# A change to a kernel

A Trainium2 kernel in raw Bass. Each change is traced through the code before it is run; then its result is given, and at the end why.

## The inputs

From the reference program:

~~~python
kernel_name = 'mk_seq_preln_d1_jaxref_r8_d2fe36'
~~~

The reference program's inputs, by name, type and shape:

~~~text
L0_attn_x: float32 [32, 256, 128]
L0_attn_norm_weight: float32 [128]
L0_attn_w_qkv: float32 [3072, 128]
L0_attn_w_out: float32 [128, 1024]
L0_attn_persist_mem: float32 [16, 4, 64]
L0_ffn_wf: float32 [128, 128]
L0_ffn_uf: float32 [128, 128]
L0_ffn_bf: float32 [128]
L0_ffn_wi: float32 [128, 128]
L0_ffn_ui: float32 [128, 128]
L0_ffn_bi: float32 [128]
L0_ffn_wc: float32 [128, 128]
L0_ffn_uc: float32 [128, 128]
L0_ffn_bc: float32 [128]
L0_ffn_wo: float32 [128, 128]
L0_ffn_uo: float32 [128, 128]
L0_ffn_bo: float32 [128]
L0_ffn_in_c: float32 [128]
~~~

## The kernel

This version passes the check below. Parts that the changes do not touch are left out, as marked.

~~~python
import concourse.bass as bass
from concourse import mybir
from contextlib import ExitStack
NB, NT, D = 32, 256, 128
NH, DH, NPM = 16, 64, 4
DI = NH * DH
P = 128
NPAIR = NH // 2
QT = NT // P
NKEY = NT + NPM
NEND = NKEY - 2 * P
Q1 = P - NPM
QE = NT - NEND
SCOL = NT + (NT - Q1)
CHUNKS = [(0, 0, 0), (1, Q1, NT)]
SW0 = P + NPM
KE = NPAIR // 2 * NEND
WS = 64.0
RS = 256.0
LOWEST = -3e38
EPS_LN = 1e-5
# ... lines 22 to 28 stand in the diff
        out[name] = (at, at + n)
        at += n
    return out, at
def wait(eng, sem, count):
    if isinstance(count, int) and count <= 0:
        return
    eng.wait_ge(sem, count)
def build(nc, x, x_last, w_qkv_t, w_out_t, norm_w, pm_k, pm_v, ffn_w, ffn_b, bo_row, consts_f32, consts_cast,
# ... lines 37 to 41 left out
    C32, _ = const_slices(CONSTS_F32)
    CS, NCONST = const_slices(CONSTS_CAST)
    ctx = ExitStack()
    with ctx:
        def sb(name, shape, dt):
            return ctx.enter_context(nc.sbuf_tensor(name, shape, dt))
        def sem(name):
            return ctx.enter_context(nc.semaphore(name))
        x_sb = sb("x_sb", [P, NB, QT * D], f32)
# ... lines 51 to 54 left out
        pre = sb("pre", [P, NB, QT * D], f32)
        pre_f = pre[:, :, :].rearrange("p b n -> p (b n)")
        w_raw = pre_f[:, 0:3 * DI]
        f_raw = pre_f[:, 3 * DI:3 * DI + 8 * P]
        c_raw = pre_f[:, 3 * DI + 8 * P:3 * DI + 8 * P + NCONST]
        assert 3 * DI + 8 * P + NCONST <= NB * QT * D
        w_hi = sb("w_hi", [P, 3 * DI], f16)
        w_lo = sb("w_lo", [P, 3 * DI], f16)
        f_hi = sb("f_hi", [P, 8, P], f16)
        f_lo = sb("f_lo", [P, 8, P], f16)
        wo_sb = sb("wo_sb", [P, NPAIR, D], f32)
        cos = sb("cos", [P, 2 * NT], f32)
        sin = sb("sin", [P, 2 * NT], f32)
        ident_f = sb("ident_f", [P, P], f32)
        ident_b = sb("ident_b", [P, P], bf16)
        mask_q = sb("mask_q", [P, SW0 + NKEY], bf16)
        mask_end = sb("mask_end", [P, KE], bf16)
# ... lines 72 to 77 stand in the diff
        nw = sb("nw", [P, 1], f32)
        bo_sb = sb("bo_sb", [1, D], f32)
        bo_one = sb("bo_one", [1, P], f32)
# ... lines 81 to 105 left out
        linv = sb("linv", [P, NT], f32)
# ... lines 107 to 111 left out
        xn = sb("xn", [P, QT * D], f32)
        xt_hi = sb("xt_hi", [P, NT], f16)
        xt_lo = sb("xt_lo", [P, NT], f16)
        th = sb("th", [P, GATES, NT], f32)
# ... lines 116 to 118 left out
        c_hi = sb("c_hi", [P, NT], f16)
        c_lo = sb("c_lo", [P, NT], f16)
        cf = sb("cf", [P, QT * D], f32)
        linv_dram = nc.dram_tensor("linv_scratch", [2, 32, 2, NT], f32, kind="Internal").ap()
        v_end_dram = nc.dram_tensor("v_end_scratch", [P, DI], f32, kind="Internal").ap()
        bank = [ctx.enter_context(nc.psum_tensor(f"bank{i}", [P, 512], f32)) for i in range(2)]
        ps_proj, ps_work = bank
        ps_st = ctx.enter_context(nc.psum_tensor("bank_st", [P, 2, 512], f32))
        ps_sm = ctx.enter_context(nc.psum_tensor("bank_sm", [P, 2, 512], f32))
# ... lines 128 to 149 stand in the diff
            return t[:, b, :] if isinstance(b, int) else t[:, bass.ds(b, 1), :].rearrange("p o n -> p (o n)")
        def at3s(t, b, lo, hi):
            return t[:, b, lo:hi] if isinstance(b, int) else t[:, bass.ds(b, 1), lo:hi].rearrange("p o n -> p (o n)")
        def real(b):
            return not isinstance(b, int) or 0 <= b < NB
        def iterations(eng, body):
# ... lines 156 to 167 stand in the diff
            def const_f32(t, name):
                return sp.dma_start(t, consts_f32[:, C32[name][0]:C32[name][1]])
            def load_x(i):
                lo, hi = XCH[i], XCH[i + 1]
                sp.dma_start(x_sb[:, lo:hi, :].rearrange("p b (q d) -> p b q d", q=QT),
                             x_d[:, lo:hi, :, :]).then_inc(ld_x[i], 16)
            sp.dma_start(x_end[:, :], x_last).then_inc(S["ld_end"], 16)
            load_x(0)
            const_f32(ident_f[:, :], "ident").then_inc(S["ld_ident"], 16)
            sp.dma_start(nw[:, :], norm_w).then_inc(S["ld_ident"], 16)
            sp.dma_start(bias_raw[:, :], ffn_b).then_inc(S["ld_ident"], 16)
            const_f32(cos[:, :], "cos").then_inc(S["ld_rope"], 16)
            const_f32(sin[:, :], "sin").then_inc(S["ld_rope"], 16)
            sp.dma_start(c_raw, consts_cast).then_inc(S["ld_c"], 16)
            sp.dma_start(pmk_raw[:, :], pm_k).then_inc(S["ld_small"], 16)
            sp.dma_start(bo_sb[:, :], bo_row).then_inc(S["ld_small"], 16)
# ... lines 184 to 193 stand in the diff
                wait(sp, S["rope_sum"], NPAIR * j + s - 1)
                sp.sem_inc(S["sp_tick"], 1)
                for i in range(2):
                    sp.dma_start(rope_c[i::2, s % 2, :], rope_b[1 - i::2, s % 2, :]).then_inc(swapped[s % 2], 16)
            def store_linv(cj):
                sp.wait_ge(S["linv_done"], cj + 1)
                sp.sem_inc(S["sp_tick"], 1)
                for b in range(2):
                    sp.dma_start(linv_dram[:, :, b, :], linv[OWN[b], :]).then_inc(S["linv_stored"], 16)
            def spread_linv(cj):
                sp.wait_ge(S["linv_stored"], 32 * (cj + 1))
                sp.sem_inc(S["sp_tick"], 1)
                wait(sp, S["norm_done"], 4 * cj)
                sp.sem_inc(S["sp_tick"], 1)
# ... lines 208 to 212 left out
            def tails(bj, half):
                col = half * DI // 2
                sp.wait_ge(S["v_done"], 4 * bj + 2 * half + 1)
                sp.sem_inc(S["sp_tick"], 1)
                sp.dma_start(v_sb[0:NPM, 0, col:col + DI // 2], pm_v[:, col:col + DI // 2]).then_inc(v_pm[half], 16)
                wait(sp, S["pv_ready"], NPAIR * (bj - 1) + 4 * half + 4)
                sp.sem_inc(S["sp_tick"], 1)
                if isinstance(bj, int) and bj == 0 and half == 0:
                    sp.wait_ge(S["ve_stored"], 16)
                    sp.wait_ge(S["casts_pool"], 11)
                rows = slice(NEND * bj, NEND * bj + NEND) if isinstance(bj, int) else bass.ds(bj * NEND, NEND)
                sp.dma_start(v_end[32 * half:32 * half + KE, col:col + DI // 2],
                             v_end_dram[rows, col:col + DI // 2].unsqueeze(0).to_broadcast([4, NEND, DI // 2])
                             ).then_inc(v_ended[half], 16)
# ... lines 227 to 254 stand in the diff
            G.memset(expo[:, :], -0.5).then_inc(S["casts_pool"], 1)
            G.memset(top[:, :, :, :], 0.0).then_inc(S["casts_pool"], 1)
            G.memset(h_hi[:, :, 0:NPM], 0.0).then_inc(S["casts_pool"], 1)
            G.memset(h_lo[:, :, 0:NPM], 0.0).then_inc(S["casts_pool"], 1)
            G.memset(bo_one[:, :], WS).then_inc(S["casts_pool"], 1)
            G.memset(eps[:, :], EPS_LN).then_inc(S["casts_pool"], 1)
            G.memset(one_e2[:, :], 1.0 + EPS_RMS).then_inc(S["casts_pool"], 1)
            G.memset(e1_e2[:, :], EPS_LN * EPS_RMS).then_inc(S["casts_pool"], 1)
# ... lines 263 to 296 left out
            def body(j, p):
                a, b, c = real(j), real(j - 1), real(j - 2)
                for s in range(NPAIR):
# ... lines 300 to 304 left out
                        rstd(j - 2)
                    if b:
                        causal(j - 1, s)
# ... lines 308 to 331 stand in the diff
                A.activation(h_hi[:, par, NPM:NKEY], ps_work[:, 0:NT], ACT.Copy, scale=nw[:, :]).then_inc(S["h_hi_done"], 1)
            h_high(0, 0)
            act.wait_ge(S["end_tr"], 1)
            A.activation(h_end[:, 0, :], ps_sum[:, 0:P], ACT.Copy, scale=nw[:, :]).then_inc(S["end_hi"], 1)
            act.wait_ge(S["ld_wv"], 16)
            cast(A.activation(w_hi[:, 2 * DI:3 * DI], w_raw[:, 2 * DI:3 * DI], ACT.Copy, scale=WS))
            act.wait_ge(S["ld_c"], 16)
            def const(name):
                return c_raw[:, CS[name][0]:CS[name][1]]
            cast(A.copy(sel_shift[:, :, :], const("sel_shift").unsqueeze(2).to_broadcast([P, NPAIR, P])))
            cast(A.copy(sel_end[:, :, :], const("sel_shift").unsqueeze(2).to_broadcast([P, NPAIR, NEND])))
            cast(A.copy(ident_b[:, :], const("ident")))
            cast(A.copy(mask_q[:, :], const("mask_q")))
            act.wait_ge(S["ld_small"], 64)
# ... lines 346 to 357 stand in the diff
                    A.activation(raw[:, 1, 2 * u:2 * u + 2, :].rearrange("p c n -> p (c n)"), (ps_pv, ps_sum)[u][:, :],
                                 ACT.Copy, scale=1.0 / WS).then_inc(S["ve_copied"], 1)
            def hi(j, s):
                act.wait_ge(S["rope_sum"], NPAIR * j + s + 1)
                wait(act, S["sm_ready"], NPAIR * (j - 1) + s + 1)
                A.activation(qk_h[:, s, :].rearrange("p (u n) -> p u n", u=2)[:, :, 0:NT],
                             qk[:, s, :].rearrange("p (u n) -> p u n", u=2)[:, :, 0:NT], ACT.Copy).then_inc(S["hi_done"], 1)
# ... lines 365 to 384 left out
            def raw_copy(bj, par, s):
# ... lines 386 to 388 left out
                if isinstance(bj, int) and bj == 1 and s == 0:
                    act.wait_ge(S["ve_stored"], 16)
                A.activation(raw[:, par, s, :], ps_pv[:, 0:NT], ACT.Copy, scale=1.0 / RS).then_inc(S["raw_done"], 1)
            def value_copy(bj, m):
                kc, col = m % 2, m // 2 * 512
                act.wait_ge(S["v_ready"], 4 * bj + m + 1)
# ... lines 395 to 400 stand in the diff
                    act.wait_ge(S["state_done"], dj + 1)
                    A.activation(th[:, 0, :], ps_work[:, 0:NT], ACT.Tanh, bias=bias_half[:, 0:1], scale=0.5 / WS)
                    A.activation(th[:, 1, :], ps_work[:, NT:2 * NT], ACT.Tanh, bias=bias_half[:, 1:2],
                                 scale=0.5 / WS).then_inc(S["gate_read"], 1)
                else:
                    A.activation(th[:, 2, :], ps_work[:, 0:NT], ACT.Tanh, bias=bias_raw[:, 2:3], scale=1.0 / WS)
                    A.activation(at3(pre, dj), ps_work[:, NT:2 * NT], ACT.Copy).then_inc(S["gate_read"], 1)
# ... lines 408 to 414 stand in the diff
                    if s == 3 and b:
                        copy_top(j - 1, 1)
                    if s == 7 and a:
# ... lines 418 to 424 stand in the diff
                    if s == 5 and real(j + 1):
                        h_high(j + 1, 1 - p)
                    if s == 6 and a:
# ... lines 428 to 440 left out
                    if s == 0 and c:
                        raw_copy(j - 2, p, NPAIR - 1)
                    if s >= 1 and b:
# ... lines 444 to 463 stand in the diff
            chain = [0]
            def link(ins):
                chain[0] += 1
                ins.then_inc(S["dve_pro"], 1)
                dve.wait_ge(S["dve_pro"], chain[0])
            def hold():
                V.sem_inc(S["dve_tick"], 1)
            def moments(src, mv, n):
                for q in range(n):
                    last = V.bn_aggr(mv[:, q, :], src[:, q, :])
                return last
            def normalise(q, src):
                return V.tensor_scalar(xn0[:, q * D:(q + 1) * D], src, sh_mv[:, q, 0:1], sh_r[:, q:q + 1],
                                       ALU.subtract, ALU.mult)
            def h_low(b, par):
                dve.wait_ge(S["h_hi_done"], b + 1)
                V.scalar_tensor_tensor(h_lo[:, par, NPM:NKEY], ps_work[:, 0:NT], nw[:, :], h_hi[:, par, NPM:NKEY],
                                       ALU.mult, ALU.subtract).then_inc(S["h_lo_done"], 1)
            dve.wait_ge(S["ld_end"], 16)
            V.bn_stats(sh[:, QT, :], x_end[:, :])
            dve.wait_ge(ld_x[0], 16)
# ... lines 485 to 509 stand in the diff
                                           ALU.subtract).then_inc(S["casts_dve"], 1)
                link(V.memset(c2[:, :], 2.0))
                link(V.tensor_scalar(c2[:, :], c2[:, :], bias_raw[:, 3:4], None, ALU.mult))
                link(V.tensor_copy(c_hi[:, :], c2[:, :]))
                V.tensor_tensor(c_lo[:, :], c2[:, :], c_hi[:, :], ALU.subtract).then_inc(S["state_done"], 1)
# ... lines 515 to 531 left out
            def end_sum(bj):
                dve.wait_ge(S["end_exp"], 2 * bj + 2)
                wait(dve, S["sum_ready"], 4 * bj)
                V.tensor_reduce(prob_end_sum[0:64, :, :], prob_end[0:64, :, :, :].rearrange("p e s q -> p e q s"), AX.X,
                                ALU.add).then_inc(S["end_summed"], 1)
            def invert(cj):
                dve.wait_ge(S["sum_ready"], 4 * cj + 4)
# ... lines 539 to 549 stand in the diff
                V.tensor_tensor(at3(x_sb, cj), ps_sum[:, NT:2 * NT], at3(x_sb, cj), ALU.add).then_inc(S["x1_done"], 1)
                dve.wait_ge(S["x1_done"], cj + 1)
                hold()
                V.bn_stats(sx[:, 0, :], at3s(x_sb, cj, 0, D))
                V.bn_stats(sx[:, 1, :], at3s(x_sb, cj, D, 2 * D)).then_inc(S["dve_c"], 1)
                dve.wait_ge(S["dve_c"], cj + 1)
                hold()
                moments(sx, sx_mv, QT).then_inc(S["sx_done"], 1)
            def second_norm(cj):
                dve.wait_ge(S["sx_rstd"], cj + 1)
                wait(dve, S["xt_ready"], cj)
                for q in range(QT):
                    last = V.tensor_scalar(xn[:, q * D:(q + 1) * D], at3s(x_sb, cj, q * D, (q + 1) * D),
# ... lines 563 to 572 stand in the diff
                dve.wait_ge(S["dve_h"], n)
                hold()
                moments(sh, sh_mv, QT).then_inc(S["h_stats"], 1)
            def first_norm(n):
                dve.wait_ge(S["h_rstd"], n + 1)
                dve.wait_ge(S["h_tr"], n)
                for q in range(QT):
                    last = normalise(q, at3s(x_sb, n, q * D, (q + 1) * D))
# ... lines 581 to 587 stand in the diff
                    V.scalar_tensor_tensor(ga[:, :], th[:, 0, :], 1.0, c2[:, :], ALU.add, ALU.mult).then_inc(S["dve_s"], 1)
                    V.scalar_tensor_tensor(gb[:, :], th[:, 1, :], 1.0, th[:, 2, :], ALU.add, ALU.mult).then_inc(S["dve_s"], 1)
                elif part == 1:
                    dve.wait_ge(S["dve_s"], 4 * dj + 2)
                    V.scalar_tensor_tensor(c2[:, :], ga[:, :], 0.5, gb[:, :], ALU.mult, ALU.add).then_inc(S["dve_s"], 1)
                elif part == 2:
                    dve.wait_ge(S["dve_s"], 4 * dj + 3)
                    V.tensor_copy(c_hi[:, :], c2[:, :]).then_inc(S["dve_s"], 1)
                else:
                    dve.wait_ge(S["dve_s"], 4 * dj + 4)
                    V.tensor_tensor(c_lo[:, :], c2[:, :], c_hi[:, :], ALU.subtract).then_inc(S["state_done"], 1)
            def body(j, p):
                a, b, c, d, n = real(j), real(j - 1), real(j - 2), real(j - 3), real(j + 1)
                for s in range(NPAIR):
# ... lines 602 to 609 stand in the diff
                        xt_low(j - 3)
                    if s == 5 and n:
                        h_low(j + 1, 1 - p)
# ... lines 613 to 616 left out
                    if s == 0 and n:
                        first_stats(j + 1)
                    if s == 1 and c:
# ... lines 620 to 630 stand in the diff
                        state(j - 3, 2)
                    if s == 6 and b:
                        end_sum(j - 1)
                    if s == 6 and c:
                        residual(j - 2)
                    if s == 6 and d:
                        state(j - 3, 3)
# ... lines 638 to 652 stand in the diff
            pe.wait_ge(S["ld_ident"], 48)
            def transpose_x(j):
                pe.wait_ge(S["h_xn"], j + 1)
                wait(pe, S["v_done"], 4 * (j - 2) + 4)
                for q in range(QT):
                    last = T.transpose(ps_work[:, q * P:(q + 1) * P], xn0[:, q * D:(q + 1) * D], ident_f[:, :])
                last.then_inc(S["h_tr"], 1)
            transpose_x(0)
            pe.wait_ge(S["end_xn"], 1)
# ... lines 662 to 671 stand in the diff
                                        W[q][:, 2 * DI + u * 512:2 * DI + u * 512 + 512], start=(i == 0), stop=(i == 2))
                    last.then_inc(S["ve_ready"], 1)
# ... lines 674 to 679 stand in the diff
                    for i, (p, q) in enumerate(SPLIT):
                        last = T.matmul(ps_proj[:, u * NT:(u + 1) * NT], W[q][:, col:col + P], H[p][:, par, NPM:NKEY],
                                        start=(i == 0), stop=(i == 2))
                last.then_inc(S["qk_proj"], 1)
            def values(bj, par, m):
                if m == 0 and real(bj + 1):
# ... lines 686 to 691 left out
                for i, (p, q) in enumerate(SPLIT):
                    last = T.matmul(ps_work[:, :], H[p][:, par, kc * P:kc * P + P], W[q][:, col:col + 512],
                                    start=(i == 0), stop=(i == 2))
                last.then_inc(S["v_ready"], 1)
            def scores_for_max(j, s):
# ... lines 697 to 702 left out
                for q, c0, n in ((0, 0, SW0), (1, SW0, NKEY)):
                    for e in range(2):
                        last = T.matmul(ps_sm[:, e, c0:c0 + n], qk_h[OWN[e], s, q * P:(q + 1) * P], qk_h[OWN[e], s, NT:NT + n],
                                        start=True, stop=True)
                last.then_inc(S["sm_ready"], 1)
            def transpose_top(j, half):
                pe.wait_ge(S["max_done"], NPAIR * j + 4 * half + 4)
                for q in range(QT):
                    last = T.transpose(ps_sm[:, 0, q * P:(q + 1) * P], top[:, half, q, :], ident_f[:, :])
                last.then_inc(S["top_tr"], 1)
            def scores_t(bj, s):
# ... lines 714 to 721 left out
                for kc, q0, c0 in CHUNKS:
# ... lines 723 to 725 left out
                    for e in range(2):
                        last = T.matmul(ps_st[:, e, c0:c0 + NT - q0], sel_shift[OWN[e], s, :],
                                        top_t[OWN[e], s // 4, q0:NT], start=False, stop=True)
                if s % 4 == 0:
                    half = s // 4
                    pe.wait_ge(S["k_end_done"], 2 * bj + half + 1)
                    T.sem_inc(S["pe_tick"], 1)
# ... lines 733 to 740 left out
                    for e in range(2):
                        last = T.matmul(out_end[e], ident_b[OWN[e], 64 * e:64 * e + KE], mask_end[OWN[e], :],
                                        start=False, stop=True)
                last.then_inc(S["st_ready"], 1)
            def attend(bj, s):
# ... lines 746 to 758 left out
                for e in range(2):
                    col = (2 * s + e) * DH
                    last = T.matmul(ps_pv[OWN[e], QE:NT], v_end[:, col:col + DH], prob_end[:, e, s, :],
                                    start=False, stop=True)
                last.then_inc(S["pv_ready"], 1)
            def sums(bj, g):
# ... lines 765 to 768 left out
                for kc, q0, c0 in CHUNKS:
                    for r in range(4):
                        slot = (2 * g + r // 2) % 4
                        last = T.matmul(ps_sum[32 * r:32 * r + 32, q0:NT], ones_sum[:, g, :],
                                        prob[:, slot, r % 2, c0:c0 + NT - q0],
                                        start=(g == 0 and kc == 0), stop=False, skip_group_check=True)
                if g == 3:
                    pe.wait_ge(S["end_summed"], bj + 1)
                    for e in range(2):
                        last = T.matmul(ps_sum[:, QE:NT], ones_end[:, e, :], prob_end_sum[:, e, :],
                                        start=False, stop=(e == 1), skip_group_check=True)
                last.then_inc(S["sum_ready"], 1)
            def project_out(cj, par, n):
                pe.wait_ge(S["norm_done"], 4 * cj + n + 1)
                alone = isinstance(cj, int) and cj == NB - 1
                for s in (2 * n, 2 * n + 1):
                    for q in range(QT):
                        last = T.matmul(ps_sum[:, NT + q * D:NT + (q + 1) * D], raw[:, par, s, q * P:(q + 1) * P], wo_sb[:, s, :],
                                        start=(alone and s == 0 and q == 0), stop=(s == NPAIR - 1 and q == QT - 1),
                                        skip_group_check=True)
                if n == 3:
                    last.then_inc(S["y_ready"], 1)
            def transpose_xn(j, cj):
                pe.wait_ge(S["xn_ready"], cj + 1)
                if real(j - 1):
                    pe.wait_ge(S["v_done"], 4 * (j - 1) + 2)
                elif real(j - 2):
                    pe.wait_ge(S["v_done"], 4 * (j - 2) + 4)
# ... lines 797 to 804 stand in the diff
                    pe.wait_ge(S["xt_lo_done"], dj + 1)
                    pe.wait_ge(S["state_done"], dj + 1)
                else:
                    pe.wait_ge(S["gate_read"], 2 * dj + 1)
                for g in ((0, 1), (2,))[part]:
                    o = ps_work[:, (g % 2) * NT:(g % 2) * NT + NT]
                    for i, (p, q) in enumerate(SPLIT):
                        T.matmul(o, FW[q][:, g, :], X[p][:, :], start=(i == 0), stop=False)
                    for i, (p, q) in enumerate(SPLIT):
                        last = T.matmul(o, FW[q][:, 4 + g, :], C[p][:, :], start=False, stop=(i == 2))
                if part == 1:
                    for t in range(QT):
                        for i, (p, q) in enumerate(SPLIT):
                            last = T.matmul(ps_work[:, NT + t * D:NT + (t + 1) * D], X[p][:, t * P:(t + 1) * P],
                                            FW[q][:, 3, :], start=(i == 0), stop=(i == 2))
                last.then_inc(S["gate_ready"], 1)
            def body(j, p):
                a, b, c, d = real(j), real(j - 1), real(j - 2), real(j - 3)
                for s in range(NPAIR):
                    if s == 3 and b:
                        transpose_top(j - 1, 1)
                    if s == 7 and a:
# ... lines 827 to 836 stand in the diff
                        transpose_x(j + 1)
                    if s == 6 and a:
# ... lines 839 to 856 left out
                    if s in (2, 4, 7) and b:
                        sums(j - 1, (2, 4, 7).index(s))
# ... lines 859 to 874 stand in the diff
    for consts in (CONSTS_F32, CONSTS_CAST):
        cols, n = const_slices(consts)
        packed.append((cols, np.zeros((P, n), np.float32)))
    def put(name, a):
        for cols, c in packed:
            if name in cols:
                c[:a.shape[0], cols[name][0]:cols[name][1]] = a
# ... lines 882 to 886 left out
    both = np.array([DH ** -0.5, 1.0], np.float32) / np.float32(WS)
    put("cos", np.concatenate([np.tile(np.cos(ang), (2, 1)) * f for f in both], axis=1))
    put("sin", np.concatenate([np.tile(np.sin(ang) * sign, (2, 1)) * f for f in both], axis=1))
# ... lines 890 to 898 left out
    mask = np.zeros((P, n))
    mask[0:n] = mask[64:64 + n] = np.where(own, 0.0, -1e30)
    put("mask_end", mask)
    shift, ones_end = np.zeros((P, NPAIR)), np.zeros((P, 2, P))
    for h in range(NH):
        s, e = h // 2, h % 2
        shift[64 * e + s, s] = -1.0
# ... lines 906 to 911 stand in the diff
        ones[:, g, g::4] = 1.0 / RS
    put("ones_sum", ones.reshape(P, -1))
    return [c for _, c in packed]
def kernel(**inputs):
    import numpy as np
# ... lines 917 to 944 left out
~~~

## The check

Each version is built for the chip and then run in the instruction-level simulator with its race detector on. The run must end, and the outputs must be finite and agree with the reference within bounds. A version can fail by a data race, a semaphore race, a deadlock, NaN or inf, wrong values, a read of memory that it has not written, or a refusal by the build. The simulator fills memory that was never written with NaN and refuses most reads of bytes that still belong to an earlier tile.

## Change 1, to the kernel above

~~~diff
--- before.py
+++ after.py
@@ -22,7 +22,8 @@
 EPS_RMS = 1.1920928955078125e-07
 GATES = 3
 CONSTS_F32 = [("ident", P), ("cos", 2 * NT), ("sin", 2 * NT), ("ones_sum", 4 * 32), ("ones_end", 2 * P)]
-CONSTS_CAST = [("sel_shift", NPAIR), ("ident", P), ("mask_q", SW0 + NKEY), ("mask_end", NPAIR // 2 * NEND)]
+CONSTS_CAST = [("sel_shift", NPAIR), ("ident", P), ("mask_q", SW0 + NKEY), ("mask_end", NPAIR // 2 * NEND),
+               ("sel_lin", NH)]
 def const_slices(consts):
     at, out = 0, {}
     for name, n in consts:
@@ -72,6 +73,7 @@
         sel_shift = sb("sel_shift", [P, NPAIR, P], bf16)
         sel_end = sb("sel_end", [P, NPAIR, NEND], bf16)
         ones_sum = sb("ones_sum", [P, 4, 32], f32)
+        sel_lin = sb("sel_lin", [P, NH, DH], f32)
         ones_end = sb("ones_end", [P, 2, P], f32)
         bias_raw = sb("bias_raw", [P, 4], f32)
         bias_half = sb("bias_half", [P, 2], f32)
@@ -128,22 +130,24 @@
         ps_pv = ctx.enter_context(nc.psum_tensor("bank_pv", [P, 512], f32))
         ps_sum = ctx.enter_context(nc.psum_tensor("bank_sum", [P, 512], f32))
         S = {n: sem(n) for n in (
-            "sp_tick pe_tick ld_x0 ld_x1 ld_x2 ld_x3 ld_w ld_wv ld_c ld_ident ld_rope ld_ffn ld_small ld_wo v_pm0 v_pm1 ld_end "
+            "sp_tick pe_tick ld_x0 ld_x1 ld_b0 ld_b1 ld_b2 ld_b3 ld_w ld_wv ld_c ld_ident ld_rope ld_ffn ld_small ld_wo v_pm0 v_pm1 ld_end "
             "casts_act casts_dve casts_pool end_xn end_tr end_hi end_done ve_ready ve_copied ve_stored "
             "h_stats h_rstd h_xn h_tr h_hi_done h_lo_done "
             "qk_proj qk_read swapped0 swapped1 rope_sum hi_done sm_ready max_done top_tr top_copied "
             "st_ready exp_done causal_done pv_ready raw_done sum_ready linv_done linv_stored spread0 spread1 norm_done y_ready x1_done "
             "v_ready v_done v_end0 v_end1 sx_done sx_rstd xn_ready xt_ready xt_hi_done xt_lo_done gate_ready gate_read state_done "
-            "end_exp end_summed k_end_done cf_ready cf_done fin_sum fin_sum_pool fin_tanh fin_out fin_out_pool stored "
+            "end_exp end_summed k_end_done lin_ready pre_done cf_ready cf_done fin_sum fin_sum_pool fin_tanh fin_out fin_out_pool stored "
             "dve_tick pool_tick dve_pro dve_s dve_h dve_b dve_c pool_h pool_b").split()}
         POOL_H = 2
         swapped = [S["swapped0"], S["swapped1"]]
         spread = [S[f"spread{i}"] for i in range(2)]
         v_pm, v_ended = [S["v_pm0"], S["v_pm1"]], [S["v_end0"], S["v_end1"]]
-        FIN, FIN_DVE_ADD, FIN_DVE_RES = 8, 6, 5
-        FIN_ORDER = (0, 1, 6, 2, 3, 7, 4, 5)
-        XCH = (0, 1, 4, NB // 2, NB)
-        ld_x = [S[f"ld_x{i}"] for i in range(4)]
+        FB = 2
+        FIN_DVE, FIN_POOL = (0, 1, 3, 5, 6, 8, 9, 11, 12, 14, 15), (2, 4, 7, 10, 13)
+        FIN_STORE = (0, 1, 3, 2, 5, 6, 4, 8, 9, 7, 11, 12, 10, 14, 13, 15)
+        XCH = (0, 1, 4)
+        ld_x = [S[f"ld_x{i}"] for i in range(2)]
+        ld_b = [S[f"ld_b{i}"] for i in range(4)]
         x_d = x.rearrange("b (q p) d -> p b q d", p=P)
         out_d = out.rearrange("b (q p) d -> p b q d", p=P)
         def at3(t, b):
@@ -156,12 +160,21 @@
             for j in range(NB + 3):
                 body(j, j % 2)
         OWN = (slice(0, 64), slice(64, 128))
-        def fin_add(eng, g):
-            v = pre[:, 4 * g:4 * g + 4, :]
-            return eng.tensor_tensor(v, v, cf[:, :].unsqueeze(1).to_broadcast([P, 4, QT * D]), ALU.add)
-        def fin_res(eng, g):
-            o = x_sb[:, 4 * g:4 * g + 4, :]
-            return eng.tensor_tensor(o, o, pre[:, 4 * g:4 * g + 4, :], ALU.add)
+        WCH = ((0, 2), (2, 5), (5, NPAIR))
+        def pairs(w, lo, hi_):
+            return w[:, 0:2 * DI].rearrange("p (u n) -> p u n", u=2)[:, :, lo * P:hi_ * P]
+        def fin_pre(g):
+            return pre[:, FB * g:FB * g + FB, :]
+        def fin_x(g):
+            return x_sb[:, FB * g:FB * g + FB, :]
+        def over_batches(c):
+            return c.unsqueeze(1).to_broadcast([P, FB, QT * D])
+        def cf_bank(i):
+            return (ps_st, ps_sm)[i][:, 0, 0:NT]
+        def xt_bank(cj):
+            return ps_pv if cj == NB - 1 else ps_work
+        def rinv_last(n):
+            return (ps_st, ps_sm)[n // 2][:, n % 2, :]
         block = ctx.enter_context(nc.Block())
         @block.sync
         def _(sp):
@@ -184,10 +197,8 @@
             const_f32(ones_sum[:, :, :].rearrange("p c n -> p (c n)"), "ones_sum").then_inc(S["ld_small"], 16)
             const_f32(ones_end[:, :, :].rearrange("p e n -> p (e n)"), "ones_end").then_inc(S["ld_small"], 16)
             load_x(1)
-            sp.dma_start(f_raw, ffn_w).then_inc(S["ld_ffn"], 16)
-            sp.dma_start(wo_sb[:, :, :], w_out_t.rearrange("(c p) d -> p c d", p=P)).then_inc(S["ld_wo"], 16)
-            load_x(2)
-            load_x(3)
+            def load_batch(n):
+                sp.dma_start(x_sb[:, n, :].rearrange("p (q d) -> p q d", q=QT), x_d[:, n, :, :]).then_inc(ld_b[n % 4], 16)
             def swap(j, s):
                 sp.wait_ge(S["qk_read"], NPAIR * j + s + 1)
                 sp.sem_inc(S["sp_tick"], 1)
@@ -227,28 +238,30 @@
             def body(j, p):
                 a, b, c = real(j), real(j - 1), real(j - 2)
                 for s in range(NPAIR):
-                    if c and s == 2:
+                    if c and s == 2 and j - 2 < NB - 1:
                         store_linv(j - 2)
                     if a:
                         swap(j, s)
-                    if c and s == 2:
+                    if c and s == 2 and j - 2 < NB - 1:
                         spread_linv(j - 2)
                     if isinstance(j, int) and j == 0 and s == 5:
                         sp.wait_ge(S["ve_copied"], 2)
                         sp.dma_start(v_end_dram, raw[:, 1, 0:4, :].rearrange("p c n -> p (c n)")).then_inc(S["ve_stored"], 16)
+                    if s == 4 and real(j + 4):
+                        load_batch(j + 4)
                     if b and s == 3:
                         tails(j - 1, 1)
                     if a and s == 6:
                         tails(j, 0)
             iterations(nc.sync, body)
-            for g in (0, 1, 2, 6, 3, 7, 4, 5):
-                if g < FIN_DVE_RES:
-                    sp.wait_ge(S["fin_out"], g + 1)
+            for g in FIN_STORE:
+                if g in FIN_DVE:
+                    sp.wait_ge(S["fin_out"], FIN_DVE.index(g) + 1)
                 else:
-                    sp.wait_ge(S["fin_out_pool"], (6, 7, 5).index(g) + 1)
-                sp.dma_start(out_d[:, 4 * g:4 * g + 4, :, :],
-                             x_sb[:, 4 * g:4 * g + 4, :].rearrange("p b (q d) -> p b q d", q=QT)).then_inc(S["stored"], 16)
-            sp.wait_ge(S["stored"], 16 * FIN)
+                    sp.wait_ge(S["fin_out_pool"], FIN_POOL.index(g) + 1)
+                sp.dma_start(out_d[:, FB * g:FB * g + FB, :, :],
+                             fin_x(g).rearrange("p b (q d) -> p b q d", q=QT)).then_inc(S["stored"], 16)
+            sp.wait_ge(S["stored"], 16 * len(FIN_STORE))
         @block.gpsimd
         def _(pool):
             G = nc.gpsimd
@@ -308,24 +321,32 @@
                     if s == 1 and real(j + 1):
                         factors(QT, j + 2, POOL_H * (j + 1))
             iterations(nc.gpsimd, body)
+            def fin_add(g):
+                G.tensor_tensor(fin_pre(g), fin_pre(g), over_batches(cf[:, :]), ALU.add).then_inc(S["fin_sum_pool"], 1)
+            def fin_res(g):
+                pool.wait_ge(S["fin_tanh"], g + 1)
+                G.tensor_tensor(fin_x(g), fin_x(g), fin_pre(g), ALU.add).then_inc(S["fin_out_pool"], 1)
             pool.wait_ge(S["cf_done"], 1)
-            for g in range(FIN_DVE_ADD, FIN):
-                fin_add(G, g).then_inc(S["fin_sum_pool"], 1)
             pool.wait_ge(S["x1_done"], NB)
-            for g in (6, 7, 5):
-                pool.wait_ge(S["fin_tanh"], FIN_ORDER.index(g) + 1)
-                fin_res(G, g).then_inc(S["fin_out_pool"], 1)
+            fin_add(FIN_POOL[0])
+            for i in range(1, len(FIN_POOL)):
+                fin_add(FIN_POOL[i])
+                fin_res(FIN_POOL[i - 1])
+            fin_res(FIN_POOL[-1])
         @block.scalar
         def _(act):
             A = nc.scalar
             act.dma_start(w_raw[:, 0:2 * DI], w_qkv_t[:, 0:2 * DI]).then_inc(S["ld_w"], 16)
             act.dma_start(w_raw[:, 2 * DI:3 * DI], w_qkv_t[:, 2 * DI:3 * DI]).then_inc(S["ld_wv"], 16)
+            act.dma_start(f_raw, ffn_w).then_inc(S["ld_ffn"], 16)
+            act.dma_start(wo_sb[:, :, :], w_out_t.rearrange("(c p) d -> p c d", p=P)).then_inc(S["ld_wo"], 16)
             def cast(ins):
                 ins.then_inc(S["casts_act"], 1)
             act.wait_ge(S["ld_ident"], 48)
             cast(A.activation(bias_half[:, :], bias_raw[:, 0:2], ACT.Copy, scale=0.5))
             act.wait_ge(S["ld_w"], 16)
-            cast(A.activation(w_hi[:, 0:2 * DI], w_raw[:, 0:2 * DI], ACT.Copy, scale=WS))
+            for lo, hi_ in WCH:
+                cast(A.activation(pairs(w_hi, lo, hi_), pairs(w_raw, lo, hi_), ACT.Copy, scale=WS))
             def h_high(b, par):
                 act.wait_ge(S["h_tr"], b + 1)
                 wait(act, S["v_ready"], 4 * (b - 2) + 4)
@@ -346,12 +367,14 @@
             pk = pmk_raw[:, :].rearrange("p (c n) -> p c n", c=NPAIR)
             cast(A.copy(qk[:, :, NT:NT + NPM], pk))
             cast(A.copy(qk_h[:, :, NT:NT + NPM], pk))
+            def mask_cast():
+                cast(A.copy(mask_end[:, :], const("mask_end")))
             def late_casts():
-                cast(A.copy(mask_end[:, :], const("mask_end")))
                 act.wait_ge(S["ld_ffn"], 16)
                 fr = f_raw.rearrange("p (g n) -> p g n", g=8)
                 cast(A.activation(f_hi[:, 0:4, :], fr[:, 0:4, :], ACT.Copy, scale=WS))
                 cast(A.activation(f_hi[:, 4:8, :], fr[:, 4:8, :], ACT.Copy, scale=WS / 2))
+                cast(A.copy(sel_lin[:, :, :], const("sel_lin").unsqueeze(2).to_broadcast([P, NH, DH])))
             def end_values():
                 for u in range(2):
                     act.wait_ge(S["ve_ready"], u + 1)
@@ -395,6 +418,17 @@
                 if kc == 0:
                     wait(act, S["pv_ready"], NPAIR * (bj - 1) + m // 2 * 4 + 4)
                 A.activation(v_sb[:, kc, col:col + 512], ps_work[:, :], ACT.Copy, scale=1.0 / WS).then_inc(S["v_done"], 1)
+            def gate_tanh_last(dj):
+                act.wait_ge(S["gate_ready"], 2 * dj + 1)
+                act.wait_ge(S["state_done"], dj + 1)
+                A.activation(th[:, 0, :], ps_work[:, 0:NT], ACT.Tanh, bias=bias_half[:, 0:1], scale=0.5 / WS)
+                A.activation(th[:, 1, :], ps_work[:, NT:2 * NT], ACT.Tanh, bias=bias_half[:, 1:2],
+                             scale=0.5 / WS).then_inc(S["gate_read"], 1)
+                act.wait_ge(S["gate_ready"], 2 * dj + 2)
+                A.activation(th[:, 2, :], ps_proj[:, 0:NT], ACT.Tanh, bias=bias_raw[:, 2:3],
+                             scale=1.0 / WS).then_inc(S["gate_read"], 1)
+                act.wait_ge(S["gate_ready"], 2 * dj + 3)
+                A.activation(at3(pre, dj), ps_sum[:, NT:2 * NT], ACT.Copy).then_inc(S["pre_done"], 1)
             def gate_tanh(dj, part):
                 act.wait_ge(S["gate_ready"], 2 * dj + part + 1)
                 if part == 0:
@@ -408,7 +442,7 @@
             def xt_high(cj):
                 act.wait_ge(S["xt_ready"], cj + 1)
                 wait(act, S["gate_ready"], 2 * cj)
-                A.activation(xt_hi[:, :], ps_work[:, 0:NT], ACT.Copy).then_inc(S["xt_hi_done"], 1)
+                A.activation(xt_hi[:, :], xt_bank(cj)[:, 0:NT], ACT.Copy).then_inc(S["xt_hi_done"], 1)
             def body(j, p):
                 a, b, c, d = real(j), real(j - 1), real(j - 2), real(j - 3)
                 for s in range(NPAIR):
@@ -418,7 +452,9 @@
                         copy_top(j, 0)
                     if s == 0 and d:
                         xt_high(j - 3)
-                    if s in (1, 2) and d:
+                    if s == 1 and d and j - 3 == NB - 1:
+                        gate_tanh_last(j - 3)
+                    elif s in (1, 2) and d and j - 3 < NB - 1:
                         gate_tanh(j - 3, s - 1)
                     if s in (3, 4) and b:
                         value_copy(j - 1, s - 1)
@@ -444,20 +480,18 @@
                         raw_copy(j - 1, 1 - p, s - 1)
                     if isinstance(j, int) and j == 0 and s == 4:
                         end_values()
+                        mask_cast()
+                    if isinstance(j, int) and j == 1 and s == 4:
                         late_casts()
             iterations(nc.scalar, body)
-            act.wait_ge(S["cf_ready"], 1)
-            A.copy(cf[:, :], ps_work[:, 0:NT]).then_inc(S["cf_done"], 1)
-            d, p = 0, 0
-            for g in FIN_ORDER:
-                if g < FIN_DVE_ADD:
-                    d += 1
-                    act.wait_ge(S["fin_sum"], d)
+            act.wait_ge(S["cf_ready"], 2)
+            A.copy(cf[:, :], cf_bank(1)).then_inc(S["cf_done"], 1)
+            for g in range(NB // FB):
+                if g in FIN_DVE:
+                    act.wait_ge(S["fin_sum"], FIN_DVE.index(g) + 1)
                 else:
-                    p += 1
-                    act.wait_ge(S["fin_sum_pool"], p)
-                v = pre[:, 4 * g:4 * g + 4, :]
-                A.activation(v, v, ACT.Tanh, scale=1.0 / WS).then_inc(S["fin_tanh"], 1)
+                    act.wait_ge(S["fin_sum_pool"], FIN_POOL.index(g) + 1)
+                A.activation(fin_pre(g), fin_pre(g), ACT.Tanh, scale=1.0 / WS).then_inc(S["fin_tanh"], 1)
         @block.vector
         def _(dve):
             V = nc.vector
@@ -485,25 +519,30 @@
             V.bn_stats(sh[:, 0, :], x_sb[:, 0, 0:D])
             link(V.bn_stats(sh[:, 1, :], x_sb[:, 0, D:2 * D]))
             moments(sh, sh_mv, QT + 1).then_inc(S["h_stats"], 1)
+            def w_low(i):
+                dve.wait_ge(S["casts_act"], 2 + i)
+                lo, hi_ = WCH[i]
+                V.scalar_tensor_tensor(pairs(w_lo, lo, hi_), pairs(w_raw, lo, hi_), WS, pairs(w_hi, lo, hi_), ALU.mult,
+                                       ALU.subtract).then_inc(S["casts_dve"], 1)
+            w_low(0)
             dve.wait_ge(S["h_rstd"], 1)
             for q in range(QT):
                 last = normalise(q, x_sb[:, 0, q * D:(q + 1) * D])
             last.then_inc(S["h_xn"], 1)
             normalise(QT, x_end[:, :]).then_inc(S["end_xn"], 1)
+            w_low(1)
             h_low(0, 0)
-            dve.wait_ge(S["casts_act"], 2)
-            V.scalar_tensor_tensor(w_lo[:, 0:2 * DI], w_raw[:, 0:2 * DI], WS, w_hi[:, 0:2 * DI], ALU.mult,
-                                   ALU.subtract).then_inc(S["casts_dve"], 1)
+            w_low(2)
             dve.wait_ge(S["ld_rope"], 32)
             def end_low():
                 dve.wait_ge(S["end_hi"], 1)
                 V.scalar_tensor_tensor(h_end[:, 1, :], ps_sum[:, 0:P], nw[:, :], h_end[:, 0, :],
                                        ALU.mult, ALU.subtract).then_inc(S["end_done"], 1)
-                dve.wait_ge(S["casts_act"], 3)
+                dve.wait_ge(S["casts_act"], 5)
                 V.scalar_tensor_tensor(w_lo[:, 2 * DI:3 * DI], w_raw[:, 2 * DI:3 * DI], WS, w_hi[:, 2 * DI:3 * DI],
                                        ALU.mult, ALU.subtract).then_inc(S["casts_dve"], 1)
             def scan_starts():
-                dve.wait_ge(S["casts_act"], 12)
+                dve.wait_ge(S["casts_act"], 14)
                 fr = f_raw.rearrange("p (g n) -> p g n", g=8)
                 for u, scale in ((0, WS), (4, WS / 2)):
                     V.scalar_tensor_tensor(f_lo[:, u:u + 4, :], fr[:, u:u + 4, :], scale, f_hi[:, u:u + 4, :], ALU.mult,
@@ -539,11 +578,15 @@
                 wait(dve, S["linv_stored"], 32 * cj)
                 V.reciprocal(linv[:, :], ps_sum[:, 0:NT]).then_inc(S["linv_done"], 1)
             def divide(cj, par, n):
-                if n % 2 == 0:
-                    dve.wait_ge(spread[n // 2], 32 * (cj + 1))
                 if n == 0:
                     dve.wait_ge(S["raw_done"], NPAIR * cj + NPAIR)
                 o = raw[:, par, 2 * n:2 * n + 2, :]
+                if cj == NB - 1:
+                    dve.wait_ge(S["lin_ready"], n + 1)
+                    V.tensor_tensor(o, rinv_last(n).rearrange("p (s n) -> p s n", s=2), o, ALU.mult).then_inc(S["norm_done"], 1)
+                    return
+                if n % 2 == 0:
+                    dve.wait_ge(spread[n // 2], 32 * (cj + 1))
                 V.tensor_tensor(o, rinv[:, 2 * n:2 * n + 2, :], o, ALU.mult).then_inc(S["norm_done"], 1)
             def residual(cj):
                 dve.wait_ge(S["y_ready"], cj + 1)
@@ -563,10 +606,10 @@
                                            sx_mv[:, q, 0:1], sx_r[:, q:q + 1], ALU.subtract, ALU.mult)
                 last.then_inc(S["xn_ready"], 1)
             def first_stats(n):
-                if isinstance(n, int):
-                    for i in range(1, 4):
-                        if n == (1 if i == 1 else 3):
-                            dve.wait_ge(ld_x[i], 16)
+                if n == 1:
+                    dve.wait_ge(ld_x[1], 16)
+                if n >= 4:
+                    dve.wait_ge(ld_b[n % 4], 16 * (n // 4))
                 dve.wait_ge(S["h_xn"], n)
                 V.bn_stats(sh[:, 0, :], at3s(x_sb, n, 0, D))
                 V.bn_stats(sh[:, 1, :], at3s(x_sb, n, D, 2 * D)).then_inc(S["dve_h"], 1)
@@ -581,7 +624,7 @@
                 last.then_inc(S["h_xn"], 1)
             def xt_low(cj):
                 dve.wait_ge(S["xt_hi_done"], cj + 1)
-                V.tensor_tensor(xt_lo[:, :], ps_work[:, 0:NT], xt_hi[:, :], ALU.subtract).then_inc(S["xt_lo_done"], 1)
+                V.tensor_tensor(xt_lo[:, :], xt_bank(cj)[:, 0:NT], xt_hi[:, :], ALU.subtract).then_inc(S["xt_lo_done"], 1)
             def state(dj, part):
                 if part == 0:
                     dve.wait_ge(S["gate_read"], 2 * dj + 2)
@@ -602,8 +645,8 @@
                     if isinstance(j, int) and j == 0:
                         if s == 1:
                             end_low()
-                        if s == 6:
-                            scan_starts()
+                    if j == 1 and s == 6:
+                        scan_starts()
                     if a:
                         rotate(j, s)
                     if s == 0 and d:
@@ -620,11 +663,17 @@
                         invert(j - 2)
                     if s == 2 and n:
                         first_norm(j + 1)
+                    if s == 3 and c and j - 2 == NB - 1:
+                        divide(j - 2, p, 0)
+                        divide(j - 2, p, 1)
                     if s == 3 and d:
                         state(j - 3, 0)
                     if s == 4 and d:
                         state(j - 3, 1)
-                    if s in (4, 5) and c:
+                    if s == 4 and c and j - 2 == NB - 1:
+                        divide(j - 2, p, 2)
+                        divide(j - 2, p, 3)
+                    if s in (4, 5) and c and j - 2 < NB - 1:
                         divide(j - 2, p, 2 * (s - 4))
                         divide(j - 2, p, 2 * (s - 4) + 1)
                     if s == 5 and d:
@@ -638,15 +687,20 @@
                     if s == 7 and c:
                         second_norm(j - 2)
             iterations(nc.vector, body)
-            dve.wait_ge(S["cf_done"], 1)
-            for g in range(FIN_DVE_ADD):
-                fin_add(V, g).then_inc(S["fin_sum"], 1)
-                if g >= 2:
-                    dve.wait_ge(S["fin_tanh"], FIN_ORDER.index(g - 2) + 1)
-                    fin_res(V, g - 2).then_inc(S["fin_out"], 1)
-            for g in range(FIN_DVE_ADD - 2, FIN_DVE_RES):
-                dve.wait_ge(S["fin_tanh"], FIN_ORDER.index(g) + 1)
-                fin_res(V, g).then_inc(S["fin_out"], 1)
+            def fin_add(g):
+                V.scalar_tensor_tensor(fin_pre(g), fin_pre(g), 1.0, over_batches(cf_bank(0)), ALU.mult,
+                                       ALU.add).then_inc(S["fin_sum"], 1)
+            def fin_res(g):
+                dve.wait_ge(S["fin_tanh"], g + 1)
+                V.scalar_tensor_tensor(fin_x(g), fin_x(g), 1.0, fin_pre(g), ALU.mult, ALU.add).then_inc(S["fin_out"], 1)
+            dve.wait_ge(S["cf_ready"], 1)
+            fin_add(FIN_DVE[0])
+            for i in range(1, len(FIN_DVE)):
+                if FIN_DVE[i] == NB // FB - 1:
+                    dve.wait_ge(S["pre_done"], 1)
+                fin_add(FIN_DVE[i])
+                fin_res(FIN_DVE[i - 1])
+            fin_res(FIN_DVE[-1])
         @block.tensor
         def _(pe):
             T = nc.tensor
@@ -662,10 +716,9 @@
             T.transpose(ps_sum[:, 0:P], xn0[:, QT * D:(QT + 1) * D], ident_f[:, :]).then_inc(S["end_tr"], 1)
             SPLIT = [(0, 0), (0, 1), (1, 0)]
             H, W, FW = (h_hi, h_lo), (w_hi, w_lo), (f_hi, f_lo)
-            pe.wait_ge(S["casts_dve"], 1)
             def end_values():
                 pe.wait_ge(S["end_done"], 1)
-                pe.wait_ge(S["casts_dve"], 2)
+                pe.wait_ge(S["casts_dve"], 4)
                 for u in range(2):
                     for i, (p, q) in enumerate(SPLIT):
                         last = T.matmul((ps_pv, ps_sum)[u][:, :], h_end[:, p, :],
@@ -674,6 +727,10 @@
             def project(j, par, s):
                 if s == 0:
                     pe.wait_ge(S["h_lo_done"], j + 1)
+                if j == 0:
+                    for i, (lo, _) in enumerate(WCH):
+                        if s == lo:
+                            pe.wait_ge(S["casts_dve"], i + 1)
                 wait(pe, S["qk_read"], NPAIR * j + s)
                 for u in range(2):
                     col = u * DI + s * P
@@ -797,8 +854,53 @@
                 else:
                     pe.wait_ge(S["gate_read"], 2 * (j - 4) + 2)
                 for q in range(QT):
-                    last = T.transpose(ps_work[:, q * P:(q + 1) * P], xn[:, q * D:(q + 1) * D], ident_f[:, :])
+                    last = T.transpose(xt_bank(cj)[:, q * P:(q + 1) * P], xn[:, q * D:(q + 1) * D], ident_f[:, :])
                 last.then_inc(S["xt_ready"], 1)
+            def spread_last(n):
+                pe.wait_ge(S["linv_done"], NB)
+                for i in range(2):
+                    s = 2 * n + i
+                    last = T.matmul(rinv_last(n)[:, i * NT:(i + 1) * NT], sel_lin[:, 2 * s:2 * s + 2, :], linv[:, :],
+                                    start=True, stop=True)
+                last.then_inc(S["lin_ready"], 1)
+            def gate_bank(g):
+                return (ps_work, ps_proj)[g // 2][:, (g % 2) * NT:(g % 2) * NT + NT]
+            def gates_last_c(dj):
+                C = (c_hi, c_lo)
+                pe.wait_ge(S["state_done"], dj + 1)
+                pe.wait_ge(S["gate_read"], 2 * dj)
+                for g in range(3):
+                    for i, (p, q) in enumerate(SPLIT):
+                        T.matmul(gate_bank(g), FW[q][:, 4 + g, :], C[p][:, :], start=(i == 0 and g % 2 == 0), stop=False,
+                                 skip_group_check=True)
+            def gates_last_x(dj):
+                X = (xt_hi, xt_lo)
+                pe.wait_ge(S["xt_lo_done"], dj + 1)
+                for g in range(3):
+                    for i, (p, q) in enumerate(SPLIT):
+                        last = T.matmul(gate_bank(g), FW[q][:, g, :], X[p][:, :], start=False, stop=(i == 2),
+                                        skip_group_check=True)
+                    if g > 0:
+                        last.then_inc(S["gate_ready"], 1)
+                for t in range(QT):
+                    for i, (p, q) in enumerate(SPLIT):
+                        last = T.matmul(ps_sum[:, NT + t * D:NT + (t + 1) * D], X[p][:, t * P:(t + 1) * P],
+                                        FW[q][:, 3, :], start=(i == 0), stop=(i == 2))
+                last.then_inc(S["gate_ready"], 1)
+            def out_bias():
+                for u in range(2):
+                    for t in range(QT):
+                        T.matmul(cf_bank(u)[:, t * D:(t + 1) * D], bo_one[:, :], bo_sb[:, :], start=(t == 0), stop=False,
+                                 skip_group_check=True)
+            def out_state():
+                C = (c_hi, c_lo)
+                pe.wait_ge(S["state_done"], NB + 1)
+                for u in range(2):
+                    for t in range(QT):
+                        for i, (p, q) in enumerate(SPLIT):
+                            last = T.matmul(cf_bank(u)[:, t * D:(t + 1) * D], C[p][:, t * P:(t + 1) * P], FW[q][:, 7, :],
+                                            start=False, stop=(i == 2), skip_group_check=True)
+                    last.then_inc(S["cf_ready"], 1)
             def gates(j, dj, part):
                 X, C = (xt_hi, xt_lo), (c_hi, c_lo)
                 if part == 0:
@@ -827,10 +929,19 @@
                         transpose_top(j, 0)
                     if a:
                         project(j, p, s)
-                    if s == 0 and d:
+                    if s == 0 and d and j - 3 == NB - 1:
+                        gates_last_c(j - 3)
                         transpose_xn(j, j - 3)
-                    if s in (1, 2) and d:
+                        out_bias()
+                        gates_last_x(j - 3)
+                        out_state()
+                    elif s == 0 and d:
+                        transpose_xn(j, j - 3)
+                    if s in (1, 2) and d and j - 3 < NB - 1:
                         gates(j, j - 3, s - 1)
+                    if s in (1, 2) and c and j - 2 == NB - 1:
+                        spread_last(2 * (s - 1))
+                        spread_last(2 * (s - 1) + 1)
                     if s in (3, 4) and b:
                         values(j - 1, 1 - p, s - 1)
                     if s == 5 and real(j + 1):
@@ -859,16 +970,8 @@
                     if isinstance(j, int) and j == 0 and s == 3:
                         end_values()
                 if isinstance(j, int) and j == 2:
-                    pe.wait_ge(S["casts_dve"], 4)
+                    pe.wait_ge(S["casts_dve"], 6)
             iterations(nc.tensor, body)
-            pe.wait_ge(S["state_done"], NB + 1)
-            C = (c_hi, c_lo)
-            for t in range(QT):
-                o = ps_work[:, t * D:(t + 1) * D]
-                for i, (p, q) in enumerate(SPLIT):
-                    T.matmul(o, C[p][:, t * P:(t + 1) * P], FW[q][:, 7, :], start=(i == 0), stop=False)
-                last = T.matmul(o, bo_one[:, :], bo_sb[:, :], start=False, stop=True)
-            last.then_inc(S["cf_ready"], 1)
 def constants():
     import numpy as np
     packed = []
@@ -906,6 +1009,10 @@
         end = 32 * (s // 4) + s % 4 * NEND
         ones_end[end:end + NEND, e, 32 * (h % 4) + h // 4:32 * (h % 4) + 32:4] = 1.0 / RS
     put("sel_shift", shift)
+    lin = np.zeros((P, NH))
+    for h in range(NH):
+        lin[32 * (h % 4) + h // 4, h] = 1.0
+    put("sel_lin", lin)
     put("ones_end", ones_end.reshape(P, -1))
     ones = np.zeros((P, 4, 32))
     for g in range(4):
~~~

### Trace

1. Hunks in order.
- CONSTS_CAST gains `("sel_lin", NH)`, and SBUF gains `sel_lin` [128,16,64] f32, 4096 bytes per partition.
- Semaphores: `ld_x2/3` go; `ld_b0..3`, `lin_ready` and `pre_done` come. FB = 2 gives 16 final groups.
- Helpers: `WCH`, `pairs`, `cf_bank`, `xt_bank`, `rinv_last`.
- Sync: batches 4..31 load one by one; the linv store and spread are dropped for batch 31; new store order.
- Pool: new tail. ACT: two more DMAs, q/k weight cast in three pieces, `late_casts` moved to j=1, `gate_tanh_last`, new tail.
- DVE: `w_low`, shifted counts, `divide` from PSUM for batch 31, `scan_starts` at j=1, new tail.
- PE: shifted `casts_dve` waits, `spread_last`, `gates_last_c/x`, `out_bias`, `out_state`.
- `constants()`: the `lin` matrix.

2. `casts_act`: bias_half 1, three w_hi pieces 2,3,4, the v weights 5, sel_shift 6, sel_end 7, ident_b 8, mask_q 9, pk copies 10 and 11, mask_end 12, f_hi 13 and 14, sel_lin 15. `w_low(i)` waits 2+i, `end_low` 5, `scan_starts` 14. All match. Could `mask_end` be late for PE? Its cast is at ACT j=0, s=4, before `copy_top(0,0)` at s=7. The first waits in `scores_t` are left out.

3. `casts_dve`: w_low 1,2,3, v part 4, f_lo 5 and 6. PE waits i+1 at s = 0,2,5 with j==0. `project` at s=2 reads columns 256:384 of each half, inside piece (2,5); s=5 begins at 640, inside (5,8). `end_values` waits 4, and the end of j=2 waits 6. Consistent.

4. Does the prologue cycle? `w_low(0)` needs only ACT's second cast, which needs only DMAs. DVE then makes `h_xn`, PE transposes, ACT reaches `h_high(0, 0)` with all three weight casts already issued, and DVE's `w_low(1)` and `h_low(0, 0)` follow. No cycle.

5. Moved casts: f_raw occupies pre columns 3072:4096, c_raw 4096:4656 (8+128+392+16+16 = 560), within 8192. `pre` batch 0 is first written at j=3, batch 16 at j=19. ACT reads c_raw at j=1, so nothing is overwritten first. `scan_starts` at DVE j=1, s=6 waits on ACT's j=1, s=4. The printed ACT work up to there (`value_copy(0,3)`, `raw_copy(0,3)`) needs PE steps up to s=4, whose projections need DVE `rotate` up to step 3 or 4; no printed line needs DVE s=6. Its `state_done` is first used at j=3. Closes as far as printed.

6. Loads: at sp j, s=4 batch j+4 goes to x_sb. `first_stats(4)` at DVE j=3 waits `ld_b[0]` ≥ 16; n=17 waits `ld_b[1]` ≥ 64, where batches 5,9,13,17 give 64; n=31 waits `ld_b[3]` ≥ 112, seven loads. Can two DMAs fill one count? The Trainium skill's DMA page warns of exactly that. Batch 8 is issued after `swap(4,4)` has waited on `qk_read`, an increment by DVE at j=4, after DVE passed the batch-4 wait at j=3. Only one load per semaphore is in flight. Closed.

7. Batch 31 reciprocals, j=33. `invert(31)` waits `linv_stored` 992 = 31·32, which the stores of 0..30 give. Each matmul of `spread_last(n)` multiplies two 64-column blocks of `sel_lin` with `linv`. In `sums`, block r at group g holds pair 2g+r//2, head 4g+r; `lin[32*(h%4)+h//4, h]` picks row 32r+g, which `ones[:, g, g::4]` fills. Output partitions 0:64 are head 2s and 64:128 head 2s+1, the halves of `raw`. All 128 rows of `ps_sum` get sums, so zero times linv is finite. `sel_lin` was written by ACT at j=1, many ACT increments before.

8. Banks: rinv_last(0..3) takes st0, st1, sm0, sm1. DVE reads st0 after `lin_ready` 1 while PE writes st1, another bank. Two `start=True` writes in one bank accumulate nothing, and a start clears bits, not data. Earlier readers of these banks belong to j ≤ 32, and the sums behind `linv_done` follow their exponentials. Is `sums(31, 3)` issued before `spread_last(0)` at s=1? That call is in omitted lines; if it stood behind it, PE would wait on itself. DVE's `invert` at s=1 suggests s=0, but no printed line decides.

9. `divide(31, ...)`: one PSUM operand and one SBUF operand, [128,2,256] each, legal. `norm_done` still gives four, so `project_out` is met; the spreads stand at s=1,2 and the divides at s=3,4.

10. j=34 on PE. `gates_last_c` waits `state_done` 32 (one initial plus states 0..30) and `gate_read` 62. Gate 0 starts ps_work; gate 1 has start False, finds its bits cleared and overwrites; gate 2 starts ps_proj. `transpose_xn(34, 31)` takes the else branch, `gate_read` 62, and writes ps_pv. Its last reader is `raw_copy(31, 7)`; `divide` waited `raw_done`, and PE waited `norm_done`. ACT and DVE read ps_pv in turn through `xt_hi_done`.

11. `gates_last_x` increments `gate_ready` to 63, 64, 65; `gate_tanh_last` waits just those. ACT reads ps_work while PE writes ps_proj or ps_sum, and ps_proj while PE writes ps_sum. ps_sum[NT:] was last read by `residual(31)`, before `xn_ready` 32. Its t=1 start comes after t=0 is complete. `gate_read` reaches 64, as `state(31, 0)` wants; by then PE has finished reading c_hi/c_lo.

12. `out_bias` overwrites st0 and sm0, whose divides PE has waited for through `norm_done`. The t=0 start clears the bank, t=1 overwrites, and `out_state` adds C·FW7 to both halves after `state_done` 33, made by DVE at j=34, s=6. Nothing printed follows in PE's queue that DVE needs. Bias WS·bo is kept.

13. Tail: DVE reads ps_st after `cf_ready` 1 while PE writes ps_sm; ACT reads ps_sm after 2. Group 15 covers batches 30 and 31: PE's wait on 62 covers 30, and `pre_done` covers 31. Pool waits `cf_done`, issued by ACT after every pre copy, and `x1_done`. Tanh runs 0..15, so `fin_tanh` g+1 is right.

14. Does the tail cycle? DVE: add0, add1, res0, add3, res1, add5, res3. res3 needs tanh 2 and 3; Pool has add2 first. Pool res2 needs tanh 2; DVE add3 and add5 do not depend on it. Tanh 4 needs Pool add4, before res2. In the middle, Pool res7 needs tanh up to 7, so DVE add6, issued before res5. At the end tanh 13 needs add13, before Pool res10; tanh 15 needs DVE add15, before res14. No cycle. FIN_STORE lists all 16 groups, and each index matches its engine's order.

15. Space grows by 4 KiB for `sel_lin`; the total cannot be formed, as buffers are left out.

16. Weighing: no printed access fails. The riskiest new access is the reuse of ps_st/ps_sm for reciprocals and then for the output bias, closed by `pe.wait_ge(S["norm_done"], 4 * cj + n + 1)`. What remains is whether `mask_end` could be late for PE, the unseen place of `sums(31, 3)` and the SBUF total. The expectation is a pass.

Verdict before the run: it passes the check (chance of passing: 83 in 100).

### Result

The version passed the check. It also gave the right result on a Trainium2 chip.

## Why change 1 passed

A near version failed with a data race:

~~~text
PsumBankConflict: PSUM bank conflict (core 0): Activation READ(bank0) and the earlier PE WRITE(bank0) both use PSUM bank 0, partitions 0-31, and nothing orders them: the earlier instruction is PE instruction #9553 and engine Activation is only synchronized with PE instructions through #9547.
Prior Instruction I-24861 :  PE Matmult out=[dt.float32@bank0_set+384:[[512, 128], [1, 128]]] in=[dt.float16@f_hi_set+384:[[1024, 128], [1, 128]], dt.float16@xt_lo_set+128:[[256, 128], [1, 128]]] start_tensor_calc=False stop_tensor_calc=True tile_size=(128, 128) tile_position=(0, 0)  update:S[gate_ready]++1
[cut]
~~~

From that version to this one (the hunks that bear on the fault; 3 others are left out):

~~~diff
--- before.py
+++ after.py
@@ -427,5 +429,5 @@
                              scale=1.0 / WS).then_inc(S["gate_read"], 1)
                 act.wait_ge(S["gate_ready"], 2 * dj + 3)
-                A.activation(at3(pre, dj), ps_proj[:, NT:2 * NT], ACT.Copy).then_inc(S["pre_done"], 1)
+                A.activation(at3(pre, dj), ps_sum[:, NT:2 * NT], ACT.Copy).then_inc(S["pre_done"], 1)
             def gate_tanh(dj, part):
                 act.wait_ge(S["gate_ready"], 2 * dj + part + 1)
@@ -883,19 +885,21 @@
                 for t in range(QT):
                     for i, (p, q) in enumerate(SPLIT):
-                        last = T.matmul(ps_proj[:, NT + t * D:NT + (t + 1) * D], X[p][:, t * P:(t + 1) * P],
-                                        FW[q][:, 3, :], start=False, stop=(i == 2), skip_group_check=True)
+                        last = T.matmul(ps_sum[:, NT + t * D:NT + (t + 1) * D], X[p][:, t * P:(t + 1) * P],
+                                        FW[q][:, 3, :], start=(i == 0), stop=(i == 2))
                 last.then_inc(S["gate_ready"], 1)
             def out_bias():
-                for t in range(QT):
-                    T.matmul(ps_st[:, 0, t * D:(t + 1) * D], bo_one[:, :], bo_sb[:, :], start=(t == 0), stop=False,
-                             skip_group_check=True)
+                for u in range(2):
+                    for t in range(QT):
+                        T.matmul(cf_bank(u)[:, t * D:(t + 1) * D], bo_one[:, :], bo_sb[:, :], start=(t == 0), stop=False,
+                                 skip_group_check=True)
             def out_state():
                 C = (c_hi, c_lo)
                 pe.wait_ge(S["state_done"], NB + 1)
-                for t in range(QT):
-                    for i, (p, q) in enumerate(SPLIT):
-                        last = T.matmul(ps_st[:, 0, t * D:(t + 1) * D], C[p][:, t * P:(t + 1) * P], FW[q][:, 7, :],
-                                        start=False, stop=(i == 2), skip_group_check=True)
-                last.then_inc(S["cf_ready"], 1)
+                for u in range(2):
+                    for t in range(QT):
+                        for i, (p, q) in enumerate(SPLIT):
+                            last = T.matmul(cf_bank(u)[:, t * D:(t + 1) * D], C[p][:, t * P:(t + 1) * P], FW[q][:, 7, :],
+                                            start=False, stop=(i == 2), skip_group_check=True)
+                    last.then_inc(S["cf_ready"], 1)
             def gates(j, dj, part):
                 X, C = (xt_hi, xt_lo), (c_hi, c_lo)
~~~

The weakest place is the last batch's gate tail, where ScalarE reads one gate while TensorE is still computing the next. `gate_tanh_last` reads `ps_proj[:, 0:NT]` after `gate_ready` 2·dj+2, and PE goes straight on to the two g=3 products. This version writes them with `T.matmul(ps_sum[:, NT + t * D:...` and reads them back from `ps_sum` after 2·dj+3, so the two engines hold different banks.

In the near version the products went to `ps_proj[:, NT + t * D:...`. The message shows that write: `bank0_set+384` is NT+128, so t=1, with `xt_lo_set+128` and `gate_ready` as its update. PE #9553 lies six matmuls past #9547, which is 2 values of t times 3 splits, all after the increment that ACT waited for. The read is likely the `th[:, 2, :]` activation; the message gives only `Activation READ(bank0)`.

The rule is the message's, and the Trainium skill's PSUM page agrees: a bank and quadrant is the unit, so disjoint columns do not help. The same diff also gives ACT and DVE separate copies of the final bias term, `cf_bank(1)` and `cf_bank(0)`. Before, the term was written only to `ps_st`, with one `cf_ready` increment. The lines that read it there are not printed; if both engines read it at once, that is a pair which the same page also calls a collision. No message reports it.

The trace in hindsight. The forecast was right. Step 11 decided it: it walks `gate_ready` 63, 64, 65 and finds ACT on `ps_proj` while PE writes `ps_sum`, which is where the near version broke. Step 13 closes the second place, with DVE on `ps_st` and ACT on `ps_sm`. Step 16 ranks the `norm_done` reuse as riskiest; the near run shows that the gate tail was a real trap too. Steps 2, 5, 6 (that `qk_read` comes from DVE), 8 and 15 rest on left-out lines. For the check, the pass settles the doubts over `mask_end`, the place of `sums(31, 3)` and the SBUF total.

To carry over. When one engine drains a PSUM result while TensorE continues past the awaited increment, list every matmul issued before the next mutual wait and check that none writes the bank being read, whatever columns it uses. When a result gains a second reading engine, check that the two readers are ordered or use different banks.
